# A change to a kernel

A Trainium2 kernel in raw Bass. Each change is traced through the code before it is run; then its result is given, and at the end why.

## The inputs

The reference program's inputs, by name, type and shape:

~~~text
x: float32 [32, 64, 128]
ctx_1024: float32 [32, 1601, 128]
L0_xattn_qkv_w: float32 [384, 128]
L0_xattn_qkv_b: float32 [384]
L0_xattn_sa_out_w: float32 [128, 128]
L0_xattn_sa_out_b: float32 [128]
L0_xattn_in_proj_w: float32 [384, 128]
L0_xattn_in_proj_b: float32 [384]
L0_xattn_mha_out_w: float32 [128, 128]
L0_xattn_mha_out_b: float32 [128]
L0_xattn_lin1_w: float32 [512, 128]
L0_xattn_lin1_b: float32 [512]
L0_xattn_lin2_w: float32 [128, 512]
L0_xattn_lin2_b: float32 [128]
L0_xattn_ln1_g: float32 [128]
L0_xattn_ln1_b: float32 [128]
L0_xattn_ln2_g: float32 [128]
L0_xattn_ln2_b: float32 [128]
L0_xattn_ln3_g: float32 [128]
L0_xattn_ln3_b: float32 [128]
L0_attn_wq: float32 [128, 128]
L0_attn_w_down: float32 [128, 64]
L0_attn_wk_up: float32 [64, 128]
L0_attn_wv_up: float32 [64, 128]
L0_attn_wo: float32 [128, 128]
L0_ffn_gate_weight: float32 [32, 128]
L0_ffn_e_score_correction_bias: float32 [32]
L0_ffn_experts_gate_up: float32 [32, 128, 128]
L0_ffn_experts_down: float32 [32, 128, 64]
L0_ffn_shared_gate_w: float32 [128, 128]
L0_ffn_shared_up_w: float32 [128, 128]
L0_ffn_shared_down_w: float32 [128, 128]
L1_xattn_W_Q: float32 [128, 128]
L1_xattn_b_Q: float32 [128]
L1_xattn_W_K: float32 [128, 128]
L1_xattn_b_K: float32 [128]
L1_xattn_W_V: float32 [128, 128]
L1_xattn_b_V: float32 [128]
L1_xattn_W_O: float32 [128, 128]
L1_xattn_b_O: float32 [128]
L1_attn_Wq: float32 [128, 128]
L1_attn_bq: float32 [128]
L1_attn_Wk: float32 [128, 128]
L1_attn_bk: float32 [128]
L1_attn_Wv: float32 [128, 128]
L1_attn_bv: float32 [128]
L1_attn_Wo: float32 [128, 128]
L1_attn_bo: float32 [128]
L1_attn_Ws1: float32 [128, 64]
L1_attn_bs1: float32 [64]
L1_attn_Ws2: float32 [64, 1]
L1_attn_bs2: float32 [1]
L1_ffn_W_in: float32 [2040, 128]
L1_ffn_b_in: float32 [2040]
L1_ffn_W_out: float32 [128, 2040]
~~~

## The kernel

This version passes the check below. Parts that the changes do not touch are left out, as marked.

~~~python
from contextlib import ExitStack
import numpy as np
import concourse.bass as bass
from concourse import mybir
ALU = mybir.AluOpType
ACT = mybir.ActivationFunctionType
AX = mybir.AxisListType
F32 = mybir.dt.float32
BF16 = mybir.dt.bfloat16
B, S, D, NK = 32, 64, 128, 1601
N = B * S
CH = 512
# ... lines 13 to 23 left out
HALF = 50
# ... lines 25 to 28 left out
SLOTS = 4
ORDERS = {
    16: ("M0 K0 H0 K1 S0 H1 M1 P-1 K2 K3 S1 H2 H3 V0 M2 V1 S2 M3 P0 M4 S3 P1 M5 S4 M6 P2 S5 M7 P3 M8 S6 "
         "P4 M9 S7 M10 P5 S8 M11 P6 M12 S9 P7 M13 S10 M14 P8 M15 S11 P9 P10 S12 V2 V3 R0 P11 "),
    8: ("K0 K1 P-1 H0 K2 H1 H2 K3 V0 H3 S0 M0 M1 V1 M2 M3 S1 S2 M4 M5 M6 P0 P1 M7 M8 S3 M9 S4 M10 P2 M11 M12 V2 M13 "
        "S5 M14 S6 M15 V3 P3 P4 P5 R0 ")}
class Attention:
    def __init__(self, name, heads, cross, masked=False, values_k=D):
        self.name, self.H, self.cross, self.masked, self.values_k = name, heads, cross, masked, values_k
# ... lines 38 to 46 left out
        for i, n in enumerate(sizes):
            r, quad = divmod(i, 4)
# ... lines 49 to 63 left out
        self.early = cross and heads == 16
# ... lines 65 to 67 left out
        self.vjobs = [list(range(i, min(i + 4, len(self.tiles)))) for i in range(0, len(self.tiles), 4)]
        self.mjobs = [(u, c0, n) for u in range(4) for c0, n in self.kchunks]
        self.scale = 1.0 / float(np.sqrt(self.d))
        if cross:
# ... lines 72 to 77 stand in the diff
        return (head // 2 % 2 * 8 + head // 4 * 2 + head % 2) * S if self.halved else head * S
    def products(self):
        return [(r, i, quad, h0 + i, v0 + i * (self.d + 1) + h0 // 2 * PAD, r * S)
                for r in range(2) for i in range(self.pair) for gr, quad, h0, nh, v0, oc in self.groups if gr == r]
# ... lines 82 to 87 stand in the diff
                self.owner += [job] * self.banks_of(job)
# ... lines 89 to 108 stand in the diff
    def emptied_by(self, job):
        return {"K": ["act", "dve"], "V": ["act"], "M": ["dve"], "R": ["act", "dve"] if self.halved else ["act"]}[job[1]]
    def banks(self, job):
        first = 8 - self.work_banks
        return sorted(first + at % self.work_banks for at in self.job_at[job])
    def emptied_before(self, job):
        need = {}
        for at in self.job_at[job]:
            if at >= self.work_banks:
                for by, n in self.freed[self.owner[at - self.work_banks]].items():
                    need[by] = max(need.get(by, 0), n)
# ... lines 120 to 126 stand in the diff
SA1 = Attention("sa1", 16, False, masked=True)
W_PARTS = [("mean", 1), ("centre", D), ("ones", D), ("c_q", D), ("c_k", D), ("c_v", D), ("c_o", D), ("c_wq", D), ("bias", 64),
           ("m_sel", 8), ("quad", 4), ("ident", D), ("xa0_k", D),
# ... lines 130 to 148 left out
BIASES = ["c_bq", "c_bk", "c_bv", "c_bo", "g1", "b1", "bq0", "bk0", "bo0", "g2", "b2", "l1b0", "l1b1", "l1b2", "l1b3",
          "l2b", "g3", "b3", "bq1", "bk1", "bo1", "s_bq", "s_bk", "s_bo", "bs1", "bs2", "thr0", "thr1"]
BIAS_AT = {n: i for i, n in enumerate(BIASES)}
assert len(BIASES) <= 64
def kernel_body(nc, xT, ctxT, wpack, bpack, experts, picks, trees, outT):
    ROUTED = nc.dram_tensor("routed", (E, N), F32, kind="Internal").ap()
    ctx = ExitStack()
    with ctx:
# ... lines 157 to 159 left out
        def sem(name):
            if name not in sems:
                sems[name] = ctx.enter_context(nc.semaphore(name))
            return sems[name]
        ps = ctx.enter_context(nc.psum_tensor("ps", [128, 8, 512], F32))
# ... lines 165 to 168 left out
        ABO = sb("ABO", [128, 8192], F32)
        A = ABO[:, 0:N]
        Bt = ABO[:, N:2 * N]
        C = sb("C", [128, N], F32)
        QS = sb("QS", [128, 4, N], BF16)
        HL = sb("HL", [128, 2, N], BF16)
        HLQ = ABO[:, 2 * N:3 * N].bitcast(BF16).rearrange("p (a n) -> p a n", a=2)
# ... lines 176 to 183 left out
        Pb = sb("Pb", [128, 4, 1024], F32)
# ... lines 185 to 211 left out
        def spread(role, eng, call, c, ready, bank=hi_bank):
# ... lines 213 to 221 left out
        def layernorm(role, eng, call, src, dst, ready, gain=None, shift=None, banks_ready=None, step=None, c=None, bank=None):
# ... lines 223 to 258 left out
            def dve_scale(c):
                eng.wait_ge(xc_s, n + c + 1)
                eng.wait_ge(sem("spread"), first + c)
                if gain is None:
                    nc.vector.tensor_tensor(ck(dst, c), ck(dst, c), hi(c), ALU.mult).then_inc(out_s, 1)
                else:
                    nc.vector.scalar_tensor_tensor(ck(dst, c), ck(dst, c), bias(gain), hi(c),
                                                   ALU.mult, ALU.mult).then_inc(scaled_s, 1)
# ... lines 267 to 322 left out
        def split_halves(role, eng, call, done, stacked, kind, by_act=()):
            stacked_s = sem(f"halves_{kind}")
            parts, order = (HLQ, (0, 0, 1)) if kind == "q" else (HL, (0, 1, 0))
            if role == "sp" or role == "act" and by_act:
                eng.wait_ge(done[0], done[1] + NC - 1)
                for g in by_act if role == "act" else [g for g in range(4) if g not in by_act]:
                    for h in range(2):
# ... lines 330 to 335 left out
                        eng.dma_start(stacked[row + 34:row + 50, g, :], parts[c0:c0 + 16, order[2], :]).then_inc(stacked_s, 16)
            return stacked_s, (call + 1) * 16 * 16
        def stack_queries(eng, name, first, begin, end):
            cols = slice(first * CH, (first + 2) * CH)
            for i, (g, h, part) in enumerate((g, h, part) for g in range(4) for h in range(2) for part in range(2)):
                row, c0 = 64 * h, 32 * g + 16 * h
                if begin <= i < end:
                    if part == 0:
                        eng.dma_start(QS[row:row + 32, g, cols],
                                      HLQ[c0:c0 + 16, 0:1, cols].broadcast_to([16, 2, 2 * CH])).then_inc(sem(name), 16)
                    else:
                        eng.dma_start(QS[row + 34:row + 50, g, cols], HLQ[c0:c0 + 16, 1, cols]).then_inc(sem(name), 16)
        def project_split(role, eng, call, weights, bname, ready, parts, bank=lo_bank, chunks=range(NC)):
            pe_s, hi_s, lo_s = sem("proj_sum"), sem("proj_hi"), sem("proj_lo")
            n = call * NC
            for c in chunks:
                if role == "pe":
                    eng.wait_ge(ready[0], ready[1] + c)
                    nc.tensor.matmul(bank(c), weights, ck(T, c), start=True, stop=True).then_inc(pe_s, 1)
# ... lines 355 to 378 left out
        def cross_attention(role, eng, att, part, bname, inputs_ready=None, banks_ready=None, step=None):
# ... lines 380 to 383 left out
            freed = {"act": sem("cross_freed_act"), "dve": sem("cross_freed_dve")}
# ... lines 385 to 393 left out
            half = [slice(64 * h, 64 * h + HALF) for h in range(2)]
# ... lines 395 to 415 left out
            def banks_free(job):
                for by, count in att.emptied_before(job).items():
                    eng.wait_ge(freed[by], XA0.total[by] * past + count)
            def emptied(job, by):
                return freed[by], XA0.total[by] * past + att.freed[job][by]
            def filled_with(job):
                return filled, att.filled[job]
            def unit(b, x):
                return b * NE + x
# ... lines 425 to 431 left out
            def buffer(b, x):
# ... lines 433 to 525 left out
            def pe_scores(b, x):
                if x == 0:
                    if att.early and b == 0:
                        eng.wait_ge(sem("proj_lo"), 2 * NC)
                    for by in att.freed[(b, "R", 0)]:
                        eng.wait_ge(*emptied((b, "R", 0), by))
# ... lines 532 to 548 left out
            def pe_product(b, x):
                if x == 0:
                    if att.early and b == 0:
                        eng.wait_ge(early_act, 8)
                    else:
                        eng.wait_ge(*emptied((b, "V", 3), "act"))
# ... lines 555 to 582 left out
            def act_exp(b, x):
                n = att.tiles[att.exps[x][0]][1]
                banks = len(att.exps[x]) * att.W // 512
                if unit(b, x) >= 4:
                    eng.wait_ge(pv, units + unit(b, x) - 3)
                eng.wait_ge(scores, units + unit(b, x) + 1)
# ... lines 589 to 595 left out
            def act_keys(b, j):
# ... lines 597 to 602 left out
                nc.scalar.activation(keys(b)[:, 0, c0:c0 + n], work(job)[:, 0:n], ACT.Identity, bias=bias(f"bk{t[-1]}")
                                     ).then_inc(freed["act"], 1)
# ... lines 605 to 625 left out
            def pool_own(b):
# ... lines 627 to 632 left out
                nc.gpsimd.tensor_tensor(out, both[:, :, 0, :], mine[0], ALU.mult).then_inc(own, 1)
                nc.gpsimd.tensor_tensor(both[:, :, 1, :], both[:, :, 1, :], mine[1], ALU.mult).then_inc(own, 1)
                eng.wait_ge(own, 3 * b + 2)
                nc.gpsimd.tensor_tensor(out, out, both[:, :, 1, :], ALU.add).then_inc(own, 1)
            def act_shift_rows(b):
# ... lines 638 to 640 left out
                nc.scalar.activation(QW[row:row + 2, b % 3, :], work(job)[row:row + 2, :], ACT.Copy).then_inc(freed["act"], 1)
            def dve_keys_low(b, j):
                job = (b, "K", j)
                c0, n = att.kchunks[j]
                eng.wait_ge(*emptied(job, "act"))
                nc.vector.scalar_tensor_tensor(keys(b)[:, 1, c0:c0 + n], work(job)[:, 0:n], bias(f"bk{t[-1]}"),
                                               keys(b)[:, 0, c0:c0 + n], ALU.add, ALU.subtract).then_inc(freed["dve"], 1)
            def dve_maxima(b, j):
# ... lines 649 to 654 left out
                if last - first > 1:
                    nc.vector.reduce_max(MX[:, b % 2, 2 * j:2 * j + 1], ps[:, first, 0:n], AX.X)
                    nc.vector.reduce_max(MX[:, b % 2, 2 * j + 1:2 * j + 2], ps[:, last, 0:n], AX.X).then_inc(freed["dve"], 1)
                elif att.halved:
                    nc.vector.reduce_max(MX[:, b % 2, 2 * j:2 * j + 2], work(job)[:, :, 0:n], AX.X).then_inc(freed["dve"], 1)
                else:
                    nc.vector.reduce_max(MX[:, b % 2, j:j + 1], work(job)[:, 0:n], AX.X).then_inc(freed["dve"], 1)
            def dve_shift(b):
                eng.wait_ge(*emptied((b, "M", len(att.mjobs) - 1), "dve"))
# ... lines 664 to 672 left out
                nc.vector.scalar_tensor_tensor(MH[:, b % 2, 0:att.units, 0], top, -2.0, top, ALU.mult, ALU.add).then_inc(mx, 1)
                eng.wait_ge(mx, 2 * items + 2 * b + 2)
                nc.vector.scalar_tensor_tensor(MH[:, b % 2, 0:att.units, 1], top, -1.0, MH[:, b % 2, 0:att.units, 0],
                                               ALU.mult, ALU.subtract).then_inc(negm, 1)
            def dve_shift_rows(b):
                job = (b, "R", 0)
                eng.wait_ge(*filled_with(job))
                nc.vector.tensor_copy(QW[96:98, b % 3, :], work(job)[96:98, :]).then_inc(freed["dve"], 1)
            def pool_queries(b):
# ... lines 682 to 687 left out
                nc.gpsimd.tensor_tensor(
                    QW[0:rows, b % 3, :].rearrange("p (g h q) -> p g h q", g=4, h=2),
                    QS[0:rows, :, b * S:(b + 1) * S].unsqueeze(2).broadcast_to([rows, 4, 2, S]),
                    mask.unsqueeze(1).unsqueeze(3).broadcast_to([rows, 4, 2, S]), ALU.mult).then_inc(qbuilt, 1)
# ... lines 692 to 703 left out
            def sp_stack(b, begin=0, end=16):
                if begin == 0:
                    if att.early and b == 0:
                        eng.wait_ge(early_dve, 4)
                    else:
                        eng.wait_ge(*emptied((b, "K", 3), "dve"))
# ... lines 710 to 736 left out
            if part == "first":
# ... lines 738 to 746 left out
                return emptied((0, "K", 3), "dve")
# ... lines 748 to 754 left out
            if role == "pe":
                eng.wait_ge(sem("ones_set"), 2 + past)
                if att.early:
                    eng.wait_ge(early_act, 8)
                    eng.wait_ge(early_dve, 4)
                    for kind, j in PROLOGUE:
                        if kind == "M":
                            pe_maxima(0, j)
                        if kind == "K":
# ... lines 764 to 773 left out
                else:
# ... lines 775 to 778 left out
                    pe_value_bias_out()
                    for j in range(4):
                        pe_keys(1, j)
                    for j in range(len(att.mjobs)):
# ... lines 783 to 789 stand in the diff
                            pe_product(b, j)
                        if kind == "P" and j < 0 and b:
                            pe_product(b - 1, NE + j)
                        if kind == "M" and b + 1 < B:
# ... lines 794 to 798 left out
                        if kind == "K" and b + 2 < B:
# ... lines 800 to 802 left out
            if role == "act":
                if att.early:
                    for kind, j in PROLOGUE:
                        if kind == "K":
# ... lines 807 to 811 left out
                else:
                    for j in range(4):
                        act_values(0, j)
                    for j in range(4):
# ... lines 816 to 822 stand in the diff
                            act_output(b - 1)
                        if kind == "R" and j == 0 and b + 1 < B:
                            act_shift_rows(b + 1)
                        if kind == "V" and b + 1 < B:
                            act_values(b + 1, j)
                        if kind == "K" and b + 2 < B:
                            act_keys(b + 2, j)
                act_output(B - 1)
            if role == "dve":
# ... lines 832 to 839 left out
                if att.early:
                    for kind, j in PROLOGUE:
# ... lines 842 to 845 left out
                        if kind == "H":
# ... lines 847 to 855 left out
                else:
                    bias_rows()
                    bias_out()
                    for j in range(4):
                        dve_keys_low(1, j)
                    for j in range(len(att.mjobs)):
# ... lines 862 to 868 stand in the diff
                                dve_shift(b + 1)
                        if kind == "R" and att.halved and b + 1 < B:
                            dve_shift_rows(b + 1)
                        if kind == "H" and b + 2 < B:
                            dve_keys_low(b + 2, j)
            if role == "pool":
                eng.wait_ge(sem("ones_set"), 2 + past)
                for u in range(2):
                    if u:
                        eng.wait_ge(vones, 2 * past + 1)
                    nc.gpsimd.memset(V[:, u, :, 0:att.NV].rearrange("p t (h e) -> p t h e", h=att.H)[:, :, :, att.d],
                                     1.0).then_inc(vones, 1)
                if att.early:
# ... lines 882 to 889 left out
                if att.early:
                    pool_context_low(1)
                pool_context_low(2)
                for b in range(B):
                    if b + 3 < B:
                        pool_context_low(b + 3)
                    for kind, j in att.order:
                        if kind == "M" and j == 0 and b + 2 < B:
                            if att.early and b + 2 == B // 2:
# ... lines 899 to 904 left out
            if role == "sp":
                if att.early:
# ... lines 907 to 909 left out
                if att.early:
                    eng.wait_ge(sem("proj_lo"), 2 * NC)
                    stack_queries(eng, "halves_late", 2, 0, 16)
# ... lines 913 to 919 stand in the diff
                            sp_context(b + 4)
        def self_attention(role, eng, att, q_stacked, k_stacked, src, banks_ready):
            pairs, kk, rows = B // 2, att.values_k, HALF + 1
            past = 1 if att is SA1 else 0
            Oall = ABO[:, 0:B * att.NO].rearrange("p (b o) -> p b o", b=B)
            filled, mx, negm, qbuilt = (sem(f"self_{k}") for k in ("filled", "mx", "negm", "qbuilt"))
            scores, exps, pv, oev, ready = (sem(f"self_{k}") for k in ("scores", "exps", "pv", "oev", "ready"))
            freed = {"act": sem("self_freed_act"), "dve": sem("self_freed_dve")}
            before = pairs * past
            mask_rows = (sem("mask_rows"), 16 * (4 + 16 * past))
            half = [slice(64 * h, 64 * h + rows) for h in range(2)]
            owner, filled_at, emptied_at, count = [], {}, {}, {"act": 0, "dve": 0}
# ... lines 932 to 936 left out
            for job in first + later:
                if job[1] < pairs:
# ... lines 939 to 941 left out
                    for by, n in by_job.items():
                        count[by] += n
                    emptied_at[job] = {by: count[by] for by in by_job}
            def work(job):
                return ps[:, 4 + (filled_at[job] - 1) % 4, :]
            def emptied(job, by):
                return freed[by], past * count[by] + emptied_at[job][by]
            def bank_free(job):
                at = filled_at[job] - 1 - 4
                if at >= 0:
                    for by in emptied_at[owner[at]]:
                        eng.wait_ge(*emptied(owner[at], by))
# ... lines 954 to 963 left out
            def pe_maxima(p):
                eng.wait_ge(qbuilt, 2 * before + 2 * p + 2)
# ... lines 966 to 975 left out
            def pe_shift_rows(p):
                eng.wait_ge(negm, before + p + 1)
# ... lines 978 to 986 left out
            def pe_scores(p):
                for u in range(2):
                    for by in emptied_at[("R", p, u)]:
                        eng.wait_ge(*emptied(("R", p, u), by))
                if before + p:
                    eng.wait_ge(exps, before + p)
# ... lines 993 to 1000 left out
            def pe_product(p):
                eng.wait_ge(*emptied(("V", p, 0), "dve"))
                if p:
                    eng.wait_ge(oev, before + p)
                else:
                    eng.wait_ge(ready, past + 1)
                eng.wait_ge(exps, before + p + 1)
# ... lines 1008 to 1016 left out
            def act_exp(p):
                if p >= 2:
                    eng.wait_ge(pv, before + p - 1)
                eng.wait_ge(scores, before + p + 1)
                nc.scalar.activation(Pb[:, p % 2, :], ps[:, 0:2, :].rearrange("p a c -> p (a c)"), ACT.Exp, scale=att.scale
                                     ).then_inc(exps, 1)
            def act_shift_rows(p):
                for u in range(2):
                    eng.wait_ge(*filled_with(("R", p, u)))
                    for row in (32, 96) if u == 0 else (32,):
                        nc.scalar.activation(queries(p, u)[row:row + 2, :], work(("R", p, u))[row:row + 2, :], ACT.Copy
                                             ).then_inc(freed["act"], 1)
            def act_output(p):
                eng.wait_ge(pv, before + p + 1)
                nc.scalar.activation(Oall[:, 2 * p:2 * p + 2, :], ps[:, 2:4, 0:att.NO], ACT.Copy).then_inc(oev, 1)
            def dve_values(p):
                eng.wait_ge(*filled_with(("V", p, 0)))
                if p >= 2:
                    eng.wait_ge(pv, before + p - 1)
                by_head = [x.rearrange("p (g i e) -> p g i e", g=8, i=2)
                           for x in (work(("V", p, 0))[:, 0:att.NV], w(f"{att.name}_vb"))]
                nc.vector.tensor_tensor(VS[:, p % 2, :].rearrange("p (g i e) -> p g i e", g=8, i=3)[:, :, 0:3:2, :],
                                        by_head[0], by_head[1], ALU.add).then_inc(freed["dve"], 1)
            def dve_maxima(p):
                if p >= 2:
                    eng.wait_ge(negm, before + p - 1)
                for h in range(2):
                    eng.wait_ge(*filled_with(("M", p, h)))
                    nc.vector.reduce_max(MX[:, p % 2, 8 * h:8 * h + 8],
                                         work(("M", p, h)).rearrange("p (a c) -> p a c", a=att.units), AX.X
                                         ).then_inc(freed["dve"], 1)
            def dve_shift(p):
                for h in range(2):
                    eng.wait_ge(*emptied(("M", p, h), "dve"))
# ... lines 1051 to 1053 left out
                nc.vector.scalar_tensor_tensor(MH[:, p % 2, :, 0], top, -2.0, top, ALU.mult, ALU.add).then_inc(mx, 1)
                eng.wait_ge(mx, before + p + 1)
                nc.vector.scalar_tensor_tensor(MH[:, p % 2, :, 1], top, -1.0, MH[:, p % 2, :, 0],
                                               ALU.mult, ALU.subtract).then_inc(negm, 1)
            def dve_shift_rows(p):
                eng.wait_ge(*filled_with(("R", p, 1)))
                nc.vector.tensor_copy(queries(p, 1)[96:98, :], work(("R", p, 1))[96:98, :]).then_inc(freed["dve"], 1)
            def pool_queries(p):
                if p >= 4:
                    eng.wait_ge(scores, before + p - 3)
                for u in range(2):
                    if before + p + u:
                        eng.wait_ge(qbuilt, 2 * before + 2 * p + u)
# ... lines 1067 to 1130 left out
        def attention_out(role, eng, att, call, wname, den, bname, dst, residual):
# ... lines 1132 to 1183 left out
            def dve_out(c):
                eng.wait_ge(pe_s, n + c + 1)
                if bname is None:
                    ins = nc.vector.tensor_tensor(ck(dst, c), hi_bank(c), ck(residual, c), ALU.add)
                else:
                    shift = BV[:, 2:3] if att.cross else bias(bname)
                    ins = nc.vector.scalar_tensor_tensor(ck(dst, c), hi_bank(c), shift, ck(residual, c), ALU.add, ALU.add)
                ins.then_inc(out_s, 1)
# ... lines 1192 to 1214 left out
        def diagonal_attention(role, eng, ready):
# ... lines 1216 to 1218 left out
            for c in range(NC):
# ... lines 1220 to 1226 left out
                if role == "dve":
                    eng.wait_ge(s["qev"], c + 1)
                    eng.wait_ge(s["k"], c + 1)
                    nc.vector.scalar_tensor_tensor(ck(A, c), hi_bank(c), bias("c_bk"), ck(A, c),
                                                   ALU.add, ALU.mult).then_inc(s["prod"], 1)
# ... lines 1232 to 1244 left out
            for h in range(2):
                cols = slice(8 * h, 8 * h + 8)
                if role == "dve":
# ... lines 1248 to 1251 left out
                    nc.vector.scalar_tensor_tensor(COL[:, cols], hi_bank(2 * h)[:, 0:8], root, DEV[:, cols],
                                                   ALU.mult, ALU.subtract).then_inc(s["rel"], 1)
# ... lines 1254 to 1256 left out
            for h in range(2):
                cols = slice(8 * h, 8 * h + 8)
                if role == "dve":
# ... lines 1260 to 1262 left out
                    nc.vector.tensor_tensor(COL[:, cols], COL[:, cols], DEV[:, cols], ALU.mult).then_inc(s["p"], 1)
            for c in range(NC):
                spread_s, first = spread(role, eng, 1, c, (s["p"], c // 2 + 1))
            for c in range(NC):
                if role == "dve":
                    eng.wait_ge(s["vev"], c + 1)
                    eng.wait_ge(spread_s, first + c)
                    nc.vector.tensor_tensor(ck(A, c), ck(Bt, c), hi_bank(c), ALU.mult).then_inc(s["an"], 1)
# ... lines 1271 to 1318 left out
        def rotary(role, eng, call, wname, rows, srcT, ready, parts, sums):
# ... lines 1320 to 1323 left out
            for c in range(NC):
# ... lines 1325 to 1332 left out
                if role == "dve":
# ... lines 1334 to 1336 left out
                    nc.vector.tensor_tensor(ck(sums, c).rearrange("p (b q) -> p b q", b=nb),
                                            lo_bank(c).rearrange("p (b q) -> p b q", b=nb), tab(0), ALU.mult
                                            ).then_inc(s["cos"], 1)
                    nc.vector.tensor_tensor(ck(Bt, c).rearrange("p (b q) -> p b q", b=nb),
                                            hi_bank(c).rearrange("p (b q) -> p b q", b=nb), tab(1), ALU.mult
# ... lines 1342 to 1353 left out
        def moe_stage(role, eng, ready, beside):
            s = {k: sem(f"moe_{k}") for k in ("logit", "score", "chain", "parts", "turned", "weights", "gu", "gate",
                                             "hid", "mid", "down", "out", "xhi", "xlo", "wlo", "hlo")}
            NT = N // 128
            at = [0]
            def area(n):
                at[0] += n
                return ABO[:, at[0] - n:at[0]]
# ... lines 1362 to 1367 left out
            MK = area(NT * 34).rearrange("p (t e) -> p t e", t=NT)
            MK8 = area(NT * 8).rearrange("p (t e) -> p t e", t=NT)
            MR = area(NT * 34).rearrange("p (t e) -> p t e", t=NT)
# ... lines 1371 to 1377 stand in the diff
            HID = [Pb[:, 1, :], ABO[:, 0:2 * CH], ABO[:, 2 * CH:4 * CH]]
            HLO = [ABO[:, (4 + u) * CH:(5 + u) * CH].bitcast(BF16) for u in range(3)]
            def upper(x):
                return x.bitcast(BF16).rearrange("p (n t) -> p n t", t=2)[:, :, 1]
            def half(x, cc):
                return x[:, cc * CH:(cc + 1) * CH]
# ... lines 1384 to 1403 left out
            if role == "dve":
                n = [0]
                def link(ins, wait=True):
                    n[0] += 1
                    ins.then_inc(s["chain"], 1)
# ... lines 1409 to 1420 left out
                link(nc.vector.tensor_tensor(MK[:, :, 0:E].rearrange("p t (g s) -> p t g s", g=NG),
                                             SFC.rearrange("p t (g s) -> p t g s", g=NG),
                                             GM.unsqueeze(3).broadcast_to([128, NT, NG, GS]), ALU.mult))
# ... lines 1424 to 1429 left out
                link(nc.vector.tensor_tensor(TW, SC, MR[:, :, 0:E], ALU.mult))
# ... lines 1431 to 1433 left out
                link(nc.vector.tensor_tensor(TW, TW, SM.unsqueeze(2).broadcast_to([128, NT, E]), ALU.mult))
                nc.vector.tensor_scalar(TW, TW, ROUTE_SCALE, None, ALU.mult).then_inc(s["parts"], 1)
            if role == "act":
                for i, bank in enumerate(turned_banks):
                    eng.wait_ge(s["turned"], i + 1)
# ... lines 1439 to 1445 stand in the diff
                    return w("shared", k * D, (k + 1) * D)
                return CT[:, item_slot // 2, (item_slot % 2 * 3 + k) * D:(item_slot % 2 * 3 + k + 1) * D]
            def unit(sweep, item, cc):
# ... lines 1449 to 1454 stand in the diff
                return s["hid"], unit(sweep, item, cc) + 1
            def hidden_low(sweep, item, cc):
                return s["hlo"], sweep * 2 * (NI - 1) + 2 * (item - 1) + cc + 1
# ... lines 1458 to 1461 left out
            def up(sweep, item, cc):
                x = ck(T, 2 * sweep + cc)
                slot = (item - 1) % SLOTS if item else None
                if sweep or item:
                    eng.wait_ge(*multiplied(sweep, item - 1, cc) if item else multiplied(sweep - 1, NI - 1, cc))
# ... lines 1467 to 1471 left out
                else:
                    if cc == 0:
                        eng.wait_ge(s["wlo"], sweep * (NI - 1) + item)
# ... lines 1475 to 1478 left out
            def down(sweep, item, cc):
                slot = (item - 1) % SLOTS if item else None
                hidden = half(HID[buffer(sweep, item)], cc)
                if not item:
                    if sweep:
                        eng.wait_ge(s["out"], cc + 1)
                    else:
                        eng.wait_ge(s["weights"], NC)
                    eng.wait_ge(s["hid"], unit(sweep, item, cc) + 1)
                    mm = nc.tensor.matmul(ps[:, cc, :], ew(slot, 2), hidden, start=True, stop=False)
                else:
                    eng.wait_ge(*hidden_low(sweep, item, cc))
                    mm = three(ps[:, cc, :], upper(ew(slot, 2)), WL[:, slot, 2 * D:3 * D], upper(hidden),
                               half(HLO[buffer(sweep, item)], cc), False, item == NI - 1)
                mm.then_inc(s["down"], 1)
            def pool_weights(sweep, item):
                slot = (item - 1) % SLOTS
                eng.wait_ge(loads[slot], sweep * (NI - 1) * 16 // SLOTS + (item - 1 - slot) * (16 // SLOTS) + 16)
                full = CT[:, slot // 2, slot % 2 * 3 * D:(slot % 2 + 1) * 3 * D]
                nc.gpsimd.tensor_tensor(WL[:, slot, :], full, upper(full), ALU.subtract).then_inc(s["wlo"], 1)
            def pool_hidden(sweep, item, cc):
                eng.wait_ge(s["hid"], unit(sweep, item, cc) + 1)
                hidden = half(HID[buffer(sweep, item)], cc)
                nc.gpsimd.tensor_tensor(half(HLO[buffer(sweep, item)], cc), hidden, upper(hidden), ALU.subtract
                                        ).then_inc(s["hlo"], 1)
            def act_item(sweep, item):
                for cc in range(2):
                    eng.wait_ge(s["gu"], unit(sweep, item, cc) + 1)
# ... lines 1507 to 1513 stand in the diff
                    if unit(sweep, item, cc) >= 6:
                        eng.wait_ge(s["down"], unit(sweep, item, cc) - 5)
                    ins = nc.vector.tensor_tensor(h, ps[:, 4 + cc, :], Pb[:, 0, cc * CH:(cc + 1) * CH], ALU.mult)
# ... lines 1517 to 1525 stand in the diff
                    eng.wait_ge(s["down"], unit(sweep, NI - 1, cc) + 1)
                    x = ck(X, 2 * sweep + cc)
                    nc.vector.tensor_tensor(x, x, ps[:, cc, :], ALU.add).then_inc(s["out"], 1)
            def sp_experts(sweep, item):
                slot = (item - 1) % SLOTS
                if sweep or item > SLOTS:
                    eng.wait_ge(s["down"], unit(sweep, item, 0) - 2 * SLOTS + (2 if item > SLOTS else 0))
# ... lines 1533 to 1548 stand in the diff
            if role == "pe":
                for i, (sweep, item) in enumerate(items):
                    for cc in range(2):
                        up(sweep, item, cc)
# ... lines 1553 to 1571 left out
            if role == "pool":
                for sweep in range(2):
                    pool_weights(sweep, 1)
                    pool_weights(sweep, 2)
                    for item in range(1, NI):
                        for cc in range(2):
                            pool_hidden(sweep, item, cc)
                        if item + 2 < NI:
# ... lines 1580 to 1582 left out
            if role == "dve":
                for i, (sweep, item) in enumerate(items):
                    dve_item(sweep, item)
                    if i == NI + 1:
# ... lines 1587 to 1590 left out
            if role == "sp":
                routed = [(sweep, item) for sweep, item in items if item]
                for sweep, item in routed[:SLOTS]:
                    sp_experts(sweep, item)
                beside(None)
# ... lines 1596 to 1603 stand in the diff
                        beside(item)
            return s["out"], 1
        def tree_stage(role, eng, ready):
            s = {k: sem(f"tree_{k}") for k in ("log", "dec", "acts", "path", "msk", "down", "out", "xlo", "wlo", "hlo")}
            loads = [sem(f"moe_load{i}") for i in range(SLOTS)]
            loads_before = 2 * (E // 2) // SLOTS * 16
# ... lines 1610 to 1614 left out
            LO = ABO[:, 0:2 * N].bitcast(BF16)
            WL = LO[:, 0:SLOTS * 3 * D].rearrange("p (s n) -> p s n", s=SLOTS)
            HLO = LO[:, 2 * N:4 * N].rearrange("p (u n) -> p u n", u=2)[:, :, 0:2 * CH]
# ... lines 1618 to 1624 left out
            def split(n):
                g = n // 2
                return g, g % SLOTS, n % 2, 2 * (g // TREES) + n % 2
# ... lines 1628 to 1631 left out
            def logits(n):
                g, slot, cc, c = split(n)
# ... lines 1634 to 1675 left out
            def dve_unit(n):
# ... lines 1677 to 1682 left out
                for k, rows, thr in ((0, INNER, "thr0"), (1, 128, "thr1")):
                    h = Pb[0:rows, n % 4, k * CH:(k + 1) * CH]
                    nc.vector.scalar_tensor_tensor(h, ps[0:rows, 6 + k, :], bias(thr, rows), h, ALU.is_ge,
                                                   ALU.mult).then_inc(s["msk"], 1)
# ... lines 1687 to 1690 left out
            def pool_weights(g):
                slot = g % SLOTS
                eng.wait_ge(loads[slot], loads_before + (g // SLOTS + 1) * 16)
# ... lines 1694 to 1702 left out
            def sp_tree(g):
                slot = g % SLOTS
                if g >= SLOTS:
                    eng.wait_ge(s["down"], 2 * (g - SLOTS) + 2)
# ... lines 1707 to 1751 left out
        def choice_stage(role, eng, ready):
# ... lines 1753 to 1777 left out
            if role == "dve":
# ... lines 1779 to 1787 left out
                nc.vector.tensor_scalar(NSB[:, 1, :], cur, 0.0, MASKED, ALU.is_ge, ALU.mult).then_inc(s["not"], 1)
# ... lines 1789 to 1817 left out
        def program(role, eng):
# ... lines 1819 to 1875 left out
            if role == "act":
                for c in range(NC):
                    eng.wait_ge(lat_pe, c + 1)
                    nc.scalar.activation(C[0:64, c * CH:(c + 1) * CH], lo_bank(c)[0:64, :], ACT.Copy).then_inc(lat, 1)
# ... lines 1880 to 1931 left out
    for r, quad, h0, nh, v0, oc in att.groups:
# ... lines 1933 to 1941 left out
    for r, quad, h0, nh, v0, oc in att.groups:
# ... lines 1943 to 1949 left out
    for r, quad, h0, nh, v0, oc in att.groups:
# ... lines 1951 to 2032 left out
    for r, quad, h0, nh, v0, oc in SA0.groups:
# ... lines 2034 to 2105 left out
        args.append(nc.dram_tensor(name, a.shape, mybir.dt.from_np(a.dtype), kind="ExternalInput").ap())
# ... lines 2107 to 2110 left out
~~~

## The check

Each version is built for the chip and then run in the instruction-level simulator with its race detector on. The run must end, and the outputs must be finite and agree with the reference within bounds. A version can fail by a data race, a semaphore race, a deadlock, NaN or inf, wrong values, a read of memory that it has not written, or a refusal by the build. The simulator fills memory that was never written with NaN and refuses most reads of bytes that still belong to an earlier tile.

## Change 1, to the kernel above

~~~diff
--- before.py
+++ after.py
@@ -72,6 +72,7 @@
             self.score_banks, self.sum_bank, self.work_banks = (3, 3, 4) if self.halved else (4, 4, 3)
             self.stacks = 8 if self.halved else 6
             self.order = [(t[0], int(t[1:])) for t in ORDERS[heads].split()]
+            self.opening = [("S", 0)] + [job for job in self.order if job != ("S", 0)] if self.early else self.order
             self.number_jobs()
             self.late = sum(1 for kind, j in self.order if kind == "P" and j < 0)
     def columns(self, head):
@@ -82,6 +83,9 @@
     def number_jobs(self):
         self.job_at, self.filled, self.freed, self.owner = {}, {}, {}, []
         count = {"act": 0, "dve": 0}
+        def emptied(job, by):
+            count[by] += 1
+            self.freed[job][by] = count[by]
         def number(*job):
             if job[0] < B:
                 self.job_at[job] = range(len(self.owner), len(self.owner) + self.banks_of(job))
@@ -89,20 +93,26 @@
                 self.filled[job] = len(self.job_at)
                 self.freed[job] = {}
                 for by in self.emptied_by(job):
-                    count[by] += 1
-                    self.freed[job][by] = count[by]
+                    if by == "act" or job[1] != "K":
+                        emptied(job, by)
         if self.early:
             for kind, j in PROLOGUE:
                 if kind in "KMR":
                     number(1 if kind == "K" else 0, kind, j)
+                if kind == "H":
+                    emptied((1, "K", j), "dve")
         else:
             for b, kind, n in ((0, "K", 4), (0, "V", 4), (1, "K", 4), (0, "M", len(self.mjobs)), (0, "R", 1)):
                 for j in range(n):
                     number(b, kind, j)
+                    if kind == "K":
+                        emptied((b, kind, j), "dve")
         for b in range(B):
             for kind, j in self.order:
                 if kind in AHEAD:
                     number(b + AHEAD[kind], kind, j)
+                if kind == "H" and b + 2 < B:
+                    emptied((b + 2, "K", j), "dve")
         self.total = dict(count)
     def banks_of(self, job):
         return 2 if job[1] == "M" and self.halved else 1
@@ -120,7 +130,7 @@
         return need
 AHEAD = {"M": 1, "R": 1, "V": 1, "K": 2}
 PROLOGUE = [(t[0], int(t[1:])) for t in (
-    "M0 a2 M1 a3 M2 b2 M3 b3 M4 c2 M5 c3 M6 d2 M7 d3 M8 v0 M9 K0 H0 M10 K1 H1 M11 K2 H2 M12 K3 H3 M13 w0 M14 M15 R0").split()]
+    "M0 a2 M1 a3 M2 b2 M3 b3 M4 c2 M5 c3 K0 M6 H0 d2 K1 M7 d3 H1 K2 M8 H2 K3 M9 H3 v0 M10 M11 M12 M13 w0 M14 M15 R0").split()]
 XA0 = Attention("xa0", 8, True)
 SA0 = Attention("sa0", 16, False, masked=True, values_k=64)
 XA1 = Attention("xa1", 16, True)
@@ -783,7 +793,7 @@
                         pe_maxima(0, j)
                     pe_shift_rows(0, 0)
                 for b in range(B):
-                    for kind, j in att.order:
+                    for kind, j in att.order if b else att.opening:
                         if kind == "S":
                             pe_scores(b, j)
                         if kind == "P" and j >= 0:
@@ -816,7 +826,7 @@
                         act_keys(1, j)
                     act_shift_rows(0)
                 for b in range(B):
-                    for kind, j in att.order:
+                    for kind, j in att.order if b else att.opening:
                         if kind == "S":
                             act_exp(b, j)
                         if kind == "P" and j == -1 and b:
@@ -862,7 +872,7 @@
                         dve_maxima(0, j)
                     dve_shift(0)
                 for b in range(B):
-                    for kind, j in att.order:
+                    for kind, j in att.order if b else att.opening:
                         if kind == "M" and b + 1 < B:
                             dve_maxima(b + 1, j)
                             if j == len(att.mjobs) - 1:
@@ -913,7 +923,7 @@
                 else:
                     sp_context(3)
                 for b in range(B):
-                    for kind, j in att.order:
+                    for kind, j in att.order if b else att.opening:
                         if kind == "H" and j == 3 and b + 2 < B:
                             sp_stack(b + 2)
                         if kind == "V" and j == 3 and b + 4 < B:
@@ -1371,7 +1381,7 @@
             TW = area(NT * E).rearrange("p (t e) -> p t e", t=NT)
             SM = area(NT)
             BYE = C[0:E, :]
-            RW = Pb[:, 2:4, :]
+            RW = [Pb[:, 2, :], Pb[:, 3, :], ABO[:, 3 * N + SLOTS * 3 * D // 2:3 * N + SLOTS * 3 * D // 2 + 2 * CH]]
             assert at[0] <= 2 * N
             XP = HLQ
             WL = ABO[:, 3 * N:4 * N].bitcast(BF16)[:, 0:SLOTS * 3 * D].rearrange("p (s n) -> p s n", s=SLOTS)
@@ -1439,7 +1449,7 @@
                     nc.scalar.activation(ck(BYE, i), ps[0:E, bank, :], ACT.Copy).then_inc(s["weights"], 1)
             NI = E // 2 + 1
             loads = [sem(f"moe_load{i}") for i in range(SLOTS)]
-            spreads = [sem(f"moe_weights{i}") for i in range(2)]
+            spreads = [sem(f"moe_weights{i}") for i in range(3)]
             stored = sem("moe_weights_stored")
             def ew(item_slot, k):
                 if item_slot is None:
@@ -1449,6 +1459,8 @@
                 return (item + sweep * NI) * 2 + cc
             def buffer(sweep, item):
                 return (sweep * NI + item) % 3
+            def routed_item(sweep, item):
+                return sweep * (NI - 1) + item - 1
             def multiplied(sweep, item, cc):
                 if item:
                     return s["mid"], sweep * 2 * (NI - 1) + 2 * (item - 1) + cc + 1
@@ -1507,7 +1519,7 @@
                     nc.scalar.activation(Pb[:, 0, cc * CH:(cc + 1) * CH], ps[:, 2 + cc, :], ACT.Silu
                                          ).then_inc(s["gate"], 1)
             def dve_item(sweep, item):
-                weights = (item - 1) % 2
+                weights = routed_item(sweep, item)
                 for cc in range(2):
                     h = half(HID[buffer(sweep, item)], cc)
                     eng.wait_ge(s["gate"], unit(sweep, item, cc) + 1)
@@ -1517,9 +1529,9 @@
                     if item:
                         ins.then_inc(s["mid"], 1)
                         if cc == 0:
-                            eng.wait_ge(spreads[weights], (sweep * (NI - 1) + item - 1 - weights) * 16 + 32)
+                            eng.wait_ge(spreads[weights % 3], weights // 3 * 32 + 32)
                         eng.wait_ge(s["mid"], unit(sweep, item, cc) + 1 - 2 * (sweep + 1))
-                        ins = nc.vector.tensor_tensor(h, h, RW[:, weights, cc * CH:(cc + 1) * CH], ALU.mult)
+                        ins = nc.vector.tensor_tensor(h, h, half(RW[weights % 3], cc), ALU.mult)
                     ins.then_inc(s["hid"], 1)
             def dve_add(sweep):
                 for cc in range(2):
@@ -1533,16 +1545,15 @@
                 eng.dma_start(CT[:, slot // 2, slot % 2 * 3 * D:(slot % 2 + 1) * 3 * D], experts[item - 1]
                               ).then_inc(loads[slot], 16)
             def sp_weights(sweep, item):
-                buffer = (item - 1) % 2
-                if item > 2:
-                    eng.wait_ge(s["hid"], unit(sweep, item - 2, 1) + 1)
-                elif sweep:
-                    eng.wait_ge(s["hid"], unit(0, NI - 2 + item - 1, 1) + 1)
+                at = routed_item(sweep, item)
+                if at >= 3:
+                    before = divmod(at - 3, NI - 1)
+                    eng.wait_ge(s["hid"], unit(before[0], before[1] + 1, 1) + 1)
                 for k in range(2):
                     e = 2 * (item - 1) + k
-                    eng.dma_start(RW[64 * k:64 * k + 64, buffer, :],
+                    eng.dma_start(RW[at % 3][64 * k:64 * k + 64, :],
                                   ROUTED[e:e + 1, sweep * 1024:(sweep + 1) * 1024].broadcast_to([64, 1024])
-                                  ).then_inc(spreads[buffer], 16)
+                                  ).then_inc(spreads[at % 3], 16)
             if role == "sp":
                 eng.wait_ge(ready[0], ready[1])
             items = [divmod(i, NI) for i in range(2 * NI)]
@@ -1596,8 +1607,11 @@
                 eng.wait_ge(s["weights"], NC)
                 eng.dma_start(ROUTED, BYE).then_inc(stored, 16)
                 eng.wait_ge(stored, 16)
+                sp_weights(*routed[0])
+                sp_weights(*routed[1])
                 for i, (sweep, item) in enumerate(routed):
-                    sp_weights(sweep, item)
+                    if i + 2 < len(routed):
+                        sp_weights(*routed[i + 2])
                     if SLOTS <= i + 2 < len(routed):
                         sp_experts(*routed[i + 2])
                     if sweep:
~~~

### Trace

1. The hunks in order.
- `opening`: a new list, `S0` first, only when `self.early`; otherwise it is `order`.
- `number_jobs`: in the early prologue and in the steady order the "dve" count of a K job is no longer taken when K is numbered, but at its H.
- `PROLOGUE`: K0..K3 and H0..H3 move forward among M6..M9 and d2, d3; v0 moves behind H3.
- PE, ACT, DVE and SP loops: batch 0 uses `att.opening`. The Pool loop keeps `att.order`.
- `RW`: three buffers, the third in `ABO`. `spreads`: three semaphores.
- `routed_item`, `dve_item` and `sp_weights`: index modulo 3, new wait values.
- SP loop of the MoE: weights two items ahead.

2. Does the "dve" count match the increments the vector engine makes? In the prologue its visible loop takes M and H in list order, and H calls `dve_keys_low`. M0..M5 give 1..6, M6 gives 7, H0 8, M7 9, H1 10, M8 11, H2 12, M9 13, H3 14. Counting K0 at its own place would have given 7 to H0 and 8 to M6, the wrong way round; `if kind == "H": emptied((1, "K", j), "dve")` repairs exactly that.

3. Steady order for 16 heads: `M0 K0 H0 K1 S0 H1 M1 ... K2 K3 S1 H2 H3`. No M stands between a K and its H, so the counts stay as they were. For 8 heads `K0 K1 P-1 H0 K2 H1 H2 K3 V0 H3 S0 M0` also places all H before M0. The guard `b + 2 < B` equals the `job[0] < B` test for K (AHEAD 2), so no key is missing for the last batches, and `self.total` is unchanged, which `XA0.total[by] * past` relies on.

4. Work banks of XA1 in the new prologue, if the 16-head object is the halved one (4 banks, M takes two). M0..M5 take 0..11, K0 12, M6 13-14, K1 15, M7 16-17, K2 18, M8 19-20, K3 21, M9 22-23. M7 reuses positions 12 and 13, so PE waits for ACT 1 and DVE 8: K0's ACT and H0. DVE reaches H0 after M6, before M7: no cycle here. M8 reuses 15 and 16 and needs H1 (10) and M7 (9). H1 stands before M8 on DVE. M9 reuses 18 and 19, so K2 and M8: H2 is 12, M8 11, both ahead of M9 on DVE. M10 (24-25) reuses 20 (M8) and 21 (K3): H3 (14) is ahead of M10. The bank waits close.

5. M8 lands on positions 19 and 20, banks 7 and 4, a split pair. `if last - first > 1:` handles it with two reductions, each on one bank. The old list had the same shape at M12 (positions 27, 28), so the split branch is not newly exercised. M9 on banks 6, 7 is contiguous.

6. Could K0 before d2 deadlock? K(1) needs the context of batch 1 and probably its low part from Pool. Pool runs lines 882 to 889 before `pool_context_low(1)`; those lines are left out. If they waited for d3's result, PE would stand at K0 with d2 and d3 behind it. The SP line that needs the late projection, `eng.wait_ge(sem("proj_lo"), 2 * NC)`, comes after 907 to 909, also left out. The projection's `proj_hi` and `proj_lo` come out of PSUM, which Pool cannot read, so a Pool share in it is unlikely. The point cannot be settled by printed lines; nothing printed makes the cycle.

7. v0 after H3: its bodies are left out. Relative order of v0, w0, R0 is the same in the PE, ACT and DVE loops, as these three walk the one list.

8. S0 first in batch 0. PE `pe_scores(0, 0)` waits `proj_lo` 8 and both emptied counts of `(0, "R", 0)`. Its banks are below the four work banks. Could a reader of d3, v0 or w0 still be on those banks? ACT and DVE each do their share of R0 after those jobs in list order, and their queues are strict FIFO, so the R0 counts stand behind them. Pool reads no PSUM. `act_exp(0, 0)` has `unit < 4`, so it needs only `scores` 1, and PE has already issued it before M0, K0. ACT then comes to K0 (batch 2). PE's K0 does not need an S-exp result to be later. Moving S0 changes nothing in the numbering, as S is not in AHEAD. Pool's unchanged order reacts to M0 only in the printed lines, and SP's to H3 and V3, whose order is kept.

9. Third RW buffer: 3N = 6144, plus `SLOTS * 3 * D // 2` = 768, so columns 6912 to 7936, within 8192. WL covers 1536 bf16, columns 6144 to 6912: adjacent, disjoint. XP is 4096 to 6144, HLO 2048 to 3584, HID up to 2048, the areas up to 2N. No printed MoE name overlaps. The tree's LO is 0 to 4096. What `beside` writes is left out.

10. Who used 6912 to 7936 before? Attention outputs through `Oall` perhaps. The first DMA into RW[2] follows `s["weights"]` NC and `stored` 16, behind the whole routing chain on DVE, PE and ACT, later than any attention reader.

11. MoE values, with E = 32 taken from the even slot arithmetic (NI 17, 16 routed per sweep). Item at 0: buffer 0, DVE waits 32. At 3: SP waits `divmod(0, 16)` = (0, 0), item 1, hid ≥ unit(0,1,1)+1 = 4, both halves of item 1 read. DVE then waits 3//3*32+32 = 64. Middle, at 16 (sweep 1 item 1): buffer 1, before (0, 13), item 14, hid ≥ 30; DVE wait 5*32+32 = 192, and uses at 1,4,...,16 are six, 6*32 = 192. Last, at 31: buffer 1, before (1, 12), item 13, hid ≥ unit(1,13,1)+1 = 62; wait 352 = 11 uses. Right.

12. Can increments from two uses mix? A DMA for item at is issued only after hid of at-3, and DVE raised that after the full count for at-3. The two DMAs in flight on one semaphore belong to one item, and the wait asks for their joint full 32. No intermediate value is used.

13. Deadlock in the SP loop: at i it waits for hid of routed i-1, then issues experts i+2, which wait for down of i-2. Hid of i-1 needs weights i-1 and experts i-1, both issued earlier (experts 0..3 and weights 0..1 before the loop). At i = 0 and `sp_weights(2)`, at < 3, no wait. The end guard `i + 2 < len(routed)` leaves exactly 32 weight loads. ROUTED is read only after `stored` 16.

14. Operands: `half(RW[weights % 3], cc)` is [128, 512] F32 at partition 0, as h. The destination `[64*k:64*k+64, :]` is [64, 1024], matching the broadcast. The local `at` and `before` in `sp_weights` shadow nothing used there. `moe_weights2` differs from `moe_weights`. One more semaphore is small, though the total cannot be formed.

15. Forecast: the changed counts, banks and buffers close. The riskiest new access is the weight DMA into `ABO` 6912..7936, closed by the waits on `s["weights"]` and `stored` and by the hid wait. The remaining doubt is K0 before d2 against the unseen Pool and SP prologue, which would be a hang. A pass is expected.

Verdict before the run: it passes the check (chance of passing: 75 in 100).

### Result

The version passed the check.

## Why change 1 passed

A near version failed with a data race:

~~~text
RaceCondition: Single-core race (core 0)
READ(C) without proper synchronization with prior op WRITE(C) which is Activation instruction #867, but this READ is only synchronized with Activation instructions through #866. The current op is SDMA packets on HWDGE queue of SP (qSPDynamicHW) engines 0,1,2,3,4,5,6,7,8,9,10,11,12,13,14,15 (#577 on engine 0).
Prior Instruction I-33044 : ACT Activation wait:S[xa1_filled]>=13 out=[dt.bfloat16@C_set+1206:[[4096, 128], [1, 395]]] in=[dt.float32@ps_set+2560:[[4096, 128], [1, 395]], dt.float32@W_set+916:[[6782, 128], [1, 1]], 1, 0] func=ActivationFunctionType.Identity  update:S[cross_freed_act]++1
[cut]
~~~

From that version to this one (the hunks that bear on the fault; 7 others are left out):

~~~diff
--- before.py
+++ after.py
@@ -84,4 +84,7 @@
         self.job_at, self.filled, self.freed, self.owner = {}, {}, {}, []
         count = {"act": 0, "dve": 0}
+        def emptied(job, by):
+            count[by] += 1
+            self.freed[job][by] = count[by]
         def number(*job):
             if job[0] < B:
@@ -91,18 +94,24 @@
                 self.freed[job] = {}
                 for by in self.emptied_by(job):
-                    count[by] += 1
-                    self.freed[job][by] = count[by]
+                    if by == "act" or job[1] != "K":
+                        emptied(job, by)
         if self.early:
             for kind, j in PROLOGUE:
                 if kind in "KMR":
                     number(1 if kind == "K" else 0, kind, j)
+                if kind == "H":
+                    emptied((1, "K", j), "dve")
         else:
             for b, kind, n in ((0, "K", 4), (0, "V", 4), (1, "K", 4), (0, "M", len(self.mjobs)), (0, "R", 1)):
                 for j in range(n):
                     number(b, kind, j)
+                    if kind == "K":
+                        emptied((b, kind, j), "dve")
         for b in range(B):
             for kind, j in self.order:
                 if kind in AHEAD:
                     number(b + AHEAD[kind], kind, j)
+                if kind == "H" and b + 2 < B:
+                    emptied((b + 2, "K", j), "dve")
         self.total = dict(count)
     def banks_of(self, job):
~~~

The order of increments on `cross_freed_dve` is where this could most easily break. The new `PROLOGUE` puts M6 between K0 and H0, and likewise M7, M8 and M9 before H1, H2 and H3, while the vector engine increments at M and at H. `if by == "act" or job[1] != "K":` with `emptied((1, "K", j), "dve")` at H numbers them as they run: M6 7, H0 8, M7 9, H1 10, M8 11, H2 12, M9 13, H3 14.

The near version had this `PROLOGUE` but counted K's "dve" share at K, giving K3 the value 13. A wait on `emptied((1, "K", 3), "dve")` then ended at M9, before H3. H2 (12) had waited for K2's ACT write, but on the vector engine only H3 waits for K3's. The message fits: the unordered write starts at column 1206 and is 395 wide, ending at 1601, and waits for `xa1_filled` 13, K3's fill number. Its source, `ps_set+2560`, is bank 5, K3's bank. It is ACT #867, with the SP read ordered only through #866. The message does not print SP's wait; that it is the one in `sp_stack` is likely.

The deciding rule is from the code: a counting wait names a job only if numbering follows the engine's increment order. The rewritten MoE buffers play no part in that message.

On a chip. No chip run of this version is shown, and a pass in the simulator leaves that open.

The trace in hindsight. The forecast was right. Step 2 decided it: it ran the increments to 14 and saw that counting at K swaps M6 and H0. It did not follow the swap to SP's read of K3's columns, which the near run shows. Steps 6 and 7 rested on left-out prologue bodies, step 9 on the unseen `beside`, step 10 on "perhaps", and step 11 on a guessed E of 32. The pass settles for the simulator that K0 before d2 makes no cycle and that no race was detected on the third `RW` buffer.

To carry over. When a job list shared by several engines is reordered and waits use precomputed counts, recount each engine's increments in the new order, and check that each job's count is taken at the list entry where that engine really increments.
